# A change to a kernel

A Trainium2 kernel in Tile for eight cores. Each change is traced through the code before it is run; then its result is given, and at the end why.

## The inputs

From the reference program:

~~~python
kernel_name = 'mk_pixart_resid_d1_seqx_r4_7ef65d'
~~~

The reference program's inputs, by name, type and shape, before any split over the cores:

~~~text
x: bfloat16 [16, 128, 256]
ctx_1024: bfloat16 [16, 128, 256]
cond_1024: bfloat16 [16, 256]
L0_xcond_ln1_w: bfloat16 [256]
L0_xcond_ln1_b: bfloat16 [256]
L0_xcond_ln2_w: bfloat16 [256]
L0_xcond_ln2_b: bfloat16 [256]
L0_xcond_Wq: bfloat16 [1024, 256]
L0_xcond_Wkv: bfloat16 [2048, 256]
L0_xcond_Wo: bfloat16 [256, 1024]
L0_ffn_router_DE: bfloat16 [256, 8]
L0_ffn_w1_eDF: bfloat16 [8, 256, 704]
L0_ffn_w3_eDF: bfloat16 [8, 256, 704]
L0_ffn_w2_eFD: bfloat16 [8, 704, 256]
L0_ffn_ws1_DF: bfloat16 [256, 704]
L0_ffn_ws3_DF: bfloat16 [256, 704]
L0_ffn_ws2_FD: bfloat16 [704, 256]
~~~

## The kernel

This version passes the check below. Lines that stand in the diff are not repeated here, as marked.

~~~python
import numpy as np
import ml_dtypes
import concourse.bass as bass
import concourse.tile as tile
from concourse import mybir
from concourse.libnrt import PhysicalAddress, get_dma_mask_from_physical, logical_to_physical_core_id
F32 = mybir.dt.float32
# ... lines 8 to 13 stand in the diff
PSUM = bass.MemoryType.PSUM
ET = mybir.EngineType
B3 = ("core_a", "core_b", "hbm")
NF = 6
FT = 704 - 5 * 128
CAP = 64
def input_shard_spec():
    return {
        "x": (B3, None, None),
        "ctx_1024": (B3, None, None),
        "cond_1024": (B3, None),
    }
def kernel(tc: tile.TileContext, ins: dict, outs: list) -> None:
    nc = tc.nc
    x, ctx, cond = ins["x"], ins["ctx_1024"], ins["cond_1024"]
    out = outs[0]
    eye = np.eye(128, dtype=np.float32)
    ltri = np.triu(np.ones((128, 128), np.float32), 1)
    cb_np = np.concatenate([eye, ltri, np.ones((128, 128), np.float32), np.tile(np.arange(8) * CAP, (128, 1))], 1)
    cb_d = nc.inline_tensor(cb_np.astype(ml_dtypes.bfloat16), name="cb")
    cf_d = nc.inline_tensor(np.concatenate([eye, np.tile(np.arange(8, dtype=np.float32), (128, 1))], 1), name="cf")
    ci_d = nc.inline_tensor(np.tile(np.arange(8 * CAP), (128, 1)).astype(np.float16), name="ci")
# ... lines 36 to 46 stand in the diff
        cf = wp.tile([128, 136], F32, name="cf_s")
        ci = wp.tile([128, 8 * CAP], F16, name="ci_s")
        pvr = wp.tile([6, 256], BF, name="pvr")
        wq = wp.tile([128, 8, 256], BF, name="wq")
# ... lines 51 to 312 stand in the diff
                rank = arm.logical % 8
# ... lines 314 to 330 stand in the diff
~~~

## The check

Each version is built for the chip and then run in the instruction-level simulator with its race detector on. The run must end, and the outputs must be finite and agree with the reference within bounds. A version can fail by a data race, a semaphore race, a deadlock, NaN or inf, wrong values, a read of memory that it has not written, or a refusal by the build. The simulator fills memory that was never written with NaN and refuses most reads of bytes that still belong to an earlier tile. Tile gives a tile its slot at its first write; tiles of one tag take their slots in the order in which the code first writes them, while other ready work may be reordered; a deadlock over slots is found when the kernel is built. The race detector takes semaphore waits and drains, with what follows from them, as order. Queue order serves between TensorE's matmuls and transposes, except in the row-tile case below; on another engine it does not order a compute instruction's write after an earlier compute instruction's read, whatever the distance. It also counts as data races, when nothing orders them, two engines on one PSUM bank and 32-partition quadrant, reads included; two matmuls from different row tiles of one tiling mode into one bank and quadrant; and two Pool instructions in which different Q7 cores both read or both write the same 16 partitions, the cores being counted from each operand's start partition. A wait on an engine's compute instruction covers its earlier compute instructions. Most reads of SBUF or PSUM bytes last written under another tensor's name are refused, padding included.

## Change 1, to the kernel above

~~~diff
--- before.py
+++ after.py
@@ -8,6 +8,7 @@
 F16 = mybir.dt.float16
 BF = mybir.dt.bfloat16
 U32 = mybir.dt.uint32
+I32 = mybir.dt.int32
 ALU = mybir.AluOpType
 ACT = mybir.ActivationFunctionType
 AX = mybir.AxisListType
@@ -36,11 +37,10 @@
     with (
         tc.tile_pool(name="w", bufs=1) as wp,
         tc.tile_pool(name="sb", bufs=2) as sb,
+        tc.tile_pool(name="s3", bufs=4) as s3,
         tc.tile_pool(name="pa", bufs=2, space=PSUM) as pa,
         tc.tile_pool(name="pb", bufs=4, space=PSUM) as pb,
     ):
-        every = wp.tile([128, 8, 512], BF, name="every")
-        nc.gpsimd.memset(every[:], 0.0)
         xin = wp.tile([128, 2, 256], BF, name="xin")
         cin = wp.tile([128, 2, 256], BF, name="cin")
         cb = wp.tile([128, 392], BF, name="cb_s")
@@ -51,262 +51,387 @@
         wkv = wp.tile([128, 16, 256], BF, name="wkv")
         wo = wp.tile([128, 2, 1024], BF, name="wo")
         rt = wp.tile([128, 2, 8], BF, name="rt")
+        every = wp.tile([128, 8, 512], BF, name="every")
+        res = [wp.tile([128, 256], BF, name=f"res{b}") for b in range(2)]
         nc.sync.dma_start(out=xin[:], in_=x[:, :, :].rearrange("b p d -> p b d"))
         nc.scalar.dma_start(out=cb[:], in_=cb_d[:, :])
         nc.sync.dma_start(out=cin[:], in_=ctx[:, :, :].rearrange("b p d -> p b d"))
+        nc.scalar.dma_start(out=pvr[4:6, :], in_=cond[:, :])
         for i, n in enumerate(["ln1_w", "ln1_b", "ln2_w", "ln2_b"]):
-            nc.gpsimd.dma_start(out=pvr[i : i + 1, :], in_=ins["L0_xcond_" + n][:].rearrange("(o d) -> o d", o=1))
-        nc.gpsimd.dma_start(out=pvr[4:6, :], in_=cond[:, :])
-        nc.scalar.dma_start(out=wq[:], in_=ins["L0_xcond_Wq"][:, :].rearrange("(t p) d -> p t d", p=128))
+            nc.scalar.dma_start(out=pvr[i : i + 1, :], in_=ins["L0_xcond_" + n][:].rearrange("(o d) -> o d", o=1))
+        nc.sync.dma_start(out=wq[:], in_=ins["L0_xcond_Wq"][:, :].rearrange("(t p) d -> p t d", p=128))
         wkv_src = ins["L0_xcond_Wkv"][:, :].rearrange("(t p) d -> p t d", p=128)
         nc.sync.dma_start(out=wkv[:, 0:8, :], in_=wkv_src[:, 0:8, :])
         nc.sync.dma_start(out=wkv[:, 8:16, :], in_=wkv_src[:, 8:16, :])
-        nc.sync.dma_start(out=wo[:], in_=ins["L0_xcond_Wo"][:, :].rearrange("(t p) e -> p t e", p=128))
         nc.gpsimd.dma_start(out=rt[:], in_=ins["L0_ffn_router_DE"][:, :].rearrange("(t p) e -> p t e", p=128))
         nc.gpsimd.dma_start(out=cf[:], in_=cf_d[:, :])
         nc.gpsimd.dma_start(out=ci[:], in_=ci_d[:, :])
+        nc.sync.dma_start(out=wo[:], in_=ins["L0_xcond_Wo"][:, :].rearrange("(t p) e -> p t e", p=128))
         identb, ltb, onesb, e64 = cb[:, 0:128], cb[:, 128:256], cb[:, 256:384], cb[:, 384:392]
         identf, iota8 = cf[:, 0:128], cf[:, 128:136]
+        vv = nc.vector
+        wu = wp.tile([128, 128], BF, name="wu")
+        vv.memset(wu[:], 0.0)
+        mhalf = wp.tile([128, 2], F32, name="mhalf")
+        vv.memset(mhalf[:], -0.5)
+        va = wp.tile([128, 4, 16, 65], BF, name="va")
+        vv.memset(va[:, :, :, 64:65], 1.0)
         W1, W3, W2 = {}, {}, {}
         for e in [8, 0, 1, 2, 3, 4, 5, 6, 7]:
             w1 = wp.tile([128, 2, 768], BF, name=f"w1_{e}")
             w3 = wp.tile([128, 2, 768], BF, name=f"w3_{e}")
             w2 = wp.tile([128, NF, 256], BF, name=f"w2_{e}")
             if e < 8:
-                s1, s3, s2 = ins["L0_ffn_w1_eDF"][e], ins["L0_ffn_w3_eDF"][e], ins["L0_ffn_w2_eFD"][e]
+                s1, s3_, s2 = ins["L0_ffn_w1_eDF"][e], ins["L0_ffn_w3_eDF"][e], ins["L0_ffn_w2_eFD"][e]
             else:
-                s1, s3, s2 = ins["L0_ffn_ws1_DF"][:, :], ins["L0_ffn_ws3_DF"][:, :], ins["L0_ffn_ws2_FD"][:, :]
-            nc.gpsimd.memset(w1[:, :, 704:768], 0.0)
-            nc.gpsimd.memset(w3[:, :, 704:768], 0.0)
+                s1, s3_, s2 = ins["L0_ffn_ws1_DF"][:, :], ins["L0_ffn_ws3_DF"][:, :], ins["L0_ffn_ws2_FD"][:, :]
+            vv.memset(w1[:, :, 704:768], 0.0)
+            vv.memset(w3[:, :, 704:768], 0.0)
+            vv.memset(w2[64:128, 5, :], 0.0)
             nc.sync.dma_start(out=w1[:, :, 0:704], in_=s1.rearrange("(t p) f -> p t f", p=128))
-            nc.sync.dma_start(out=w3[:, :, 0:704], in_=s3.rearrange("(t p) f -> p t f", p=128))
+            nc.sync.dma_start(out=w3[:, :, 0:704], in_=s3_.rearrange("(t p) f -> p t f", p=128))
             nc.sync.dma_start(out=w2[:, 0:5, :], in_=s2[0:640, :].rearrange("(t p) d -> p t d", p=128))
             nc.sync.dma_start(out=w2[0:FT, 5, :], in_=s2[640:704, :])
             W1[e], W3[e], W2[e] = w1, w3, w2
         rtf = wp.tile([128, 2, 8], F32, name="rtf")
-        nc.vector.tensor_copy(rtf[:], rt[:])
-        mhalf = wp.tile([128, 2], F32, name="mhalf")
-        nc.vector.memset(mhalf[:], -0.5)
         lnf = wp.tile([128, 2, 6], F32, name="lnf")
         lsc = wp.tile([128, 2, 2], F32, name="lsc")
         lbi = wp.tile([128, 2, 2], F32, name="lbi")
-        pvp = pb.tile([128, 2, 6], BF, tag="pb", name="pvp")
-        for d in range(2):
-            nc.tensor.transpose(pvp[:, d, :], pvr[:, d * 128 : d * 128 + 128], identb[0:6, 0:6])
-        nc.vector.tensor_copy(lnf[:], pvp[:])
-        for b in range(2):
-            nc.vector.scalar_tensor_tensor(lsc[:, b, :], lnf[:, :, 4 + b], 1.0, lnf[:, :, 2], ALU.add, ALU.mult)
-            nc.vector.scalar_tensor_tensor(lbi[:, b, :], lnf[:, :, 4 + b], 1.0, lnf[:, :, 3], ALU.add, ALU.mult)
-            nc.vector.tensor_add(lbi[:, b, :], lbi[:, b, :], lnf[:, :, 4 + b])
         wqT = wp.tile([128, 2, 1024], BF, name="wqT")
         wkvT = wp.tile([128, 2, 2048], BF, name="wkvT")
         woT = wp.tile([128, 8, 256], BF, name="woT")
-        kvT = wp.tile([128, 2, 512], BF, name="kvT")
-        qT = wp.tile([128, 8, 256], BF, name="qT")
-        kT = wp.tile([128, 8, 512], BF, name="kT")
-        va = wp.tile([128, 4, 16, 65], BF, name="va")
-        nc.vector.memset(va[:, :, :, 64:65], 1.0)
-        x2 = wp.tile([128, 2, 256], F32, name="x2")
-        xn = wp.tile([128, 2, 256], BF, name="xn")
-        xnT = wp.tile([128, 2, 256], BF, name="xnT")
-        mask = wp.tile([128, 2, 8], BF, name="mask")
-        Dg = wp.tile([128, 2, 8 * CAP], BF, name="Dg")
-        DT = wp.tile([128, 2, 4, 128], BF, name="DT")
-        rcs = wp.tile([128, 2, 16], F32, name="rcs")
+        kvT = [wp.tile([128, 2, 256], BF, name=f"kvT{b}") for b in range(2)]
+        qT = [wp.tile([128, 8, 128], BF, name=f"qT{b}") for b in range(2)]
+        kT = [wp.tile([128, 8, 256], BF, name=f"kT{b}") for b in range(2)]
+        x2 = [wp.tile([128, 256], F32, name=f"x2_{b}") for b in range(2)]
+        xn = [wp.tile([128, 256], BF, name=f"xn{b}") for b in range(2)]
+        xnT = [wp.tile([128, 2, 128], BF, name=f"xnT{b}") for b in range(2)]
+        mask = [wp.tile([128, 8], BF, name=f"mask{b}") for b in range(2)]
+        Dg = [wp.tile([128, 8 * CAP], BF, name=f"Dg{b}") for b in range(2)]
+        DT = [wp.tile([128, 4, 128], BF, name=f"DT{b}") for b in range(2)]
+        on = [wp.tile([128, 16, 64], BF, name=f"on{b}") for b in range(2)]
+        rcs = wp.tile([128, 32], F32, name="rcs")
+        okc = wp.tile([128, 3], BF, name="okc")
+        vcopy, acopy = vv.tensor_copy, nc.scalar.copy
+        wue = wp.tile([128, 1], BF, name="wue")
         def transp(dst3, srcs, eng):
             p = pb.tile([128, 8, 128], BF, tag="pb", name="tp")
             for i, s in enumerate(srcs):
                 nc.tensor.transpose(p[:, i, :], s, identb)
             eng(dst3, p[:, 0 : len(srcs), :])
-        vcopy, acopy, anyc = nc.vector.tensor_copy, nc.scalar.copy, nc.any.tensor_copy
-        def ln_in(b):
-            mv = sb.tile([128, 2, 2], F32, name="mv")
-            for j, src in ((0, cin), (1, xin)):
-                st = sb.tile([128, 6], F32, name="st")
-                nc.vector.bn_stats(st[:], src[:, b, :])
-                nc.vector.bn_aggr(mv[:, j, :], st[:])
+        def rstd(mv, vals, cols):
             t = sb.tile([128, 2], F32, name="rst")
             r = sb.tile([128, 2], F32, name="r")
-            nc.vector.tensor_scalar(t[:, 0:1], mv[:, 0, 1:2], 1.0, 1e-5, ALU.mult, ALU.add)
-            nc.vector.tensor_scalar(t[:, 1:2], mv[:, 1, 1:2], 1.0 + 1e-5, 1e-10, ALU.mult, ALU.add)
-            nc.gpsimd.tensor_tensor(r[:], t[:], mhalf[:], ALU.pow)
-            for j, src in ((0, cin), (1, xin)):
-                n = sb.tile([128, 256], BF, name="n")
-                nc.vector.tensor_scalar(n[:], src[:, b, :], mv[:, j, 0:1], r[:, j : j + 1], ALU.subtract, ALU.mult)
-                p = pb.tile([128, 2, 128], BF, tag="pb", name="tpk")
+            for j, (mul, add) in enumerate(vals):
+                vv.tensor_scalar(t[:, j : j + 1], mv[:, j, 1:2], mul, add, ALU.mult, ALU.add)
+            nc.gpsimd.tensor_tensor(r[:, 0:cols], t[:, 0:cols], mhalf[:, 0:cols], ALU.pow)
+            return r
+        def ln_norm(b):
+            mv = sb.tile([128, 2, 2], F32, name="mv")
+            for j, src in ((1, xin), (0, cin)):
+                st = sb.tile([128, 6], F32, name="st")
+                vv.bn_stats(st[:], src[:, b, :])
+                vv.bn_aggr(mv[:, j, :], st[:])
+            r = rstd(mv, [(1.0, 1e-5), (1.0 + 1e-5, 1e-10)], 2)
+            ns = {}
+            for j, src in ((1, xin), (0, cin)):
+                n = s3.tile([128, 256], BF, name=f"n{j}")
+                vv.tensor_scalar(n[:], src[:, b, :], mv[:, j, 0:1], r[:, j : j + 1], ALU.subtract, ALU.mult)
+                ns[j] = n
+            return ns
+        def ln_T(b, ns):
+            p = pb.tile([128, 2, 2, 128], BF, tag="pb", name="tpk")
+            for j in (1, 0):
                 for d in range(2):
-                    nc.tensor.transpose(p[:, d, :], n[:, d * 128 : d * 128 + 128], identb)
+                    nc.tensor.transpose(p[:, d, j, :], ns[j][:, d * 128 : d * 128 + 128], identb)
+            for j in (1, 0):
                 for d in range(2):
                     sc = lnf[:, d, 0:1] if j == 0 else lsc[:, b, d : d + 1]
                     bi = lnf[:, d, 1:2] if j == 0 else lbi[:, b, d : d + 1]
-                    c0 = b * 256 + j * 128
-                    nc.vector.tensor_scalar(kvT[:, d, c0 : c0 + 128], p[:, d, :], sc, bi, ALU.mult, ALU.add)
-        def proj_q(b, eng):
-            lo = b * 256 + 128
-            for u in range(2):
-                p = pb.tile([128, 4, 128], F32, tag="pb", name="pq")
-                for i in range(4):
-                    t = u * 4 + i
-                    for d in range(2):
-                        nc.tensor.matmul(p[:, i, :], wqT[:, d, t * 128 : t * 128 + 128], kvT[:, d, lo : lo + 128], start=d == 0, stop=d == 1)
-                eng(qT[:, u * 4 : u * 4 + 4, b * 128 : b * 128 + 128], p[:])
-        def proj_k(b, eng):
-            for u in range(4):
-                p = pb.tile([128, 2, 256], F32, tag="pb", name="pk")
-                for i in range(2):
-                    t = u * 2 + i
-                    for d in range(2):
-                        nc.tensor.matmul(p[:, i, :], wkvT[:, d, t * 128 : t * 128 + 128], kvT[:, d, b * 256 : b * 256 + 256], start=d == 0, stop=d == 1)
-                eng(kT[:, u * 2 : u * 2 + 2, b * 256 : b * 256 + 256], p[:])
-        def proj_v(b, eng):
-            for c in (b * 2, b * 2 + 1):
-                for g in range(2):
-                    p = pb.tile([128, 512], F32, tag="pb", name="pv_")
-                    for d in range(2):
-                        nc.tensor.matmul(p[:], kvT[:, d, c * 128 : c * 128 + 128], wkvT[:, d, 1024 + g * 512 : 1536 + g * 512], start=d == 0, stop=d == 1)
-                    eng(va[:, c, g * 8 : g * 8 + 8, 0:64], p[:].rearrange("p (h f) -> p h f", f=64))
-        def attn(b):
-            on = sb.tile([128, 16, 64], BF, name="on")
-            for g in range(4):
-                ps = pa.tile([128, 2, 2, 2, 128], F32, tag="pa", name="ps")
-                for i in range(2):
-                    t = g * 2 + i
-                    for kt in range(2):
-                        for par in range(2):
-                            rows = slice(par * 64, par * 64 + 64)
-                            k0 = b * 256 + kt * 128
-                            nc.tensor.matmul(ps[:, par, i, kt, :], kT[rows, t, k0 : k0 + 128], qT[rows, t, b * 128 : b * 128 + 128], start=True, stop=True)
-                PT = sb.tile([128, 2, 2, 2, 128], BF, name="PT")
-                nc.scalar.activation(PT[:], ps[:], ACT.Exp, scale=0.125)
-                po = pb.tile([128, 4, 65], F32, tag="pb", name="po")
-                for h in range(4):
-                    for kt in range(2):
-                        nc.tensor.matmul(po[:, h, :], PT[:, h % 2, h // 2, kt, :], va[:, b * 2 + kt, g * 4 + h, :], start=kt == 0, stop=kt == 1)
-                rc = rcs[:, b, g * 4 : g * 4 + 4].unsqueeze(2)
-                nc.vector.reciprocal(rc, po[:, :, 64:65])
-                nc.vector.tensor_tensor(on[:, g * 4 : g * 4 + 4, :], po[:, :, 0:64], rc.broadcast_to([128, 4, 64]), ALU.mult)
-            return on
-        def post(b, on):
-            ot = sb.tile([128, 8, 128], BF, name="ot")
-            onf = on[:].rearrange("p h f -> p (h f)")
-            transp(ot[:], [onf[:, t * 128 : t * 128 + 128] for t in range(8)], vcopy)
+                    dst = kvT[b][:, d, j * 128 : j * 128 + 128]
+                    if d == 0:
+                        vv.tensor_scalar(dst, p[:, d, j, :], sc, bi, ALU.mult, ALU.add)
+                    else:
+                        nc.scalar.activation(dst, p[:, d, j, :], ACT.Identity, bias=bi, scale=sc)
+        def proj_q(b, u, eng):
+            p = pb.tile([128, 4, 128], F32, tag="pb", name="pq")
+            for i in range(4):
+                t = u * 4 + i
+                for d in range(2):
+                    nc.tensor.matmul(p[:, i, :], wqT[:, d, t * 128 : t * 128 + 128], kvT[b][:, d, 128:256], start=d == 0, stop=d == 1)
+            eng(qT[b][:, u * 4 : u * 4 + 4, :], p[:])
+        def proj_k(b, u, eng):
+            p = pb.tile([128, 2, 256], F32, tag="pb", name="pk")
+            for i in range(2):
+                t = u * 2 + i
+                for d in range(2):
+                    nc.tensor.matmul(p[:, i, :], wkvT[:, d, t * 128 : t * 128 + 128], kvT[b][:, d, :], start=d == 0, stop=d == 1)
+            eng(kT[b][:, u * 2 : u * 2 + 2, :], p[:])
+        def proj_v(b, j, g, eng):
+            p = pb.tile([128, 512], F32, tag="pb", name="pv_")
+            for d in range(2):
+                nc.tensor.matmul(p[:], kvT[b][:, d, j * 128 : j * 128 + 128], wkvT[:, d, 1024 + g * 512 : 1536 + g * 512], start=d == 0, stop=d == 1)
+            eng(va[:, b * 2 + j, g * 8 : g * 8 + 8, 0:64], p[:].rearrange("p (h f) -> p h f", f=64))
+        PTs = {}
+        def S(b, g):
+            ps = pa.tile([128, 2, 2, 2, 128], F32, tag="pa", name="ps")
+            for i in range(2):
+                t = g * 2 + i
+                for kt in range(2):
+                    for par in range(2):
+                        rows = slice(par * 64, par * 64 + 64)
+                        nc.tensor.matmul(ps[:, par, i, kt, :], kT[b][rows, t, kt * 128 : kt * 128 + 128], qT[b][rows, t, :], start=True, stop=True)
+            PT = s3.tile([128, 2, 2, 2, 128], BF, tag="PT", name="PT")
+            nc.scalar.activation(PT[:], ps[:], ACT.Exp, scale=0.125)
+            PTs[b, g] = PT
+        def AV(b, g):
+            PT = PTs.pop((b, g))
+            po = pb.tile([128, 4, 65], F32, tag="pb", name="po")
+            for h in range(4):
+                for kt in range(2):
+                    nc.tensor.matmul(po[:, h, :], PT[:, h % 2, h // 2, kt, :], va[:, b * 2 + kt, g * 4 + h, :], start=kt == 0, stop=kt == 1)
+            rc = rcs[:, b * 16 + g * 4 : b * 16 + g * 4 + 4].unsqueeze(2)
+            vv.reciprocal(rc, po[:, :, 64:65])
+            vv.tensor_tensor(on[b][:, g * 4 : g * 4 + 4, :], po[:, :, 0:64], rc.broadcast_to([128, 4, 64]), ALU.mult)
+        ots = {}
+        def on_T(b, half):
+            if half == 0:
+                ots[b] = sb.tile([128, 8, 128], BF, tag="ot", name="ot")
+            onf = on[b][:].rearrange("p h f -> p (h f)")
+            transp(ots[b][:, half * 4 : half * 4 + 4, :], [onf[:, t * 128 : t * 128 + 128] for t in range(half * 4, half * 4 + 4)], vcopy)
+        xfs = {}
+        def postA(b):
+            ot = ots[b]
             pw = pb.tile([128, 256], F32, tag="pb", name="pw")
             for t in range(8):
                 nc.tensor.matmul(pw[:], ot[:, t, :], woT[:, t, :], start=t == 0, stop=t == 7)
-            nc.vector.tensor_tensor(x2[:, b, :], pw[:], xin[:, b, :], ALU.add)
+            vv.tensor_tensor(x2[b][:], pw[:], xin[:, b, :], ALU.add)
             st = sb.tile([128, 6], F32, name="st")
-            nc.vector.bn_stats(st[:], x2[:, b, :])
-            mv = sb.tile([128, 2], F32, name="mv2")
-            nc.vector.bn_aggr(mv[:], st[:])
-            t = sb.tile([128, 1], F32, name="rst2")
-            r = sb.tile([128, 1], F32, name="r2")
-            nc.vector.tensor_scalar(t[:], mv[:, 1:2], 1e-5, None, ALU.add)
-            nc.gpsimd.tensor_tensor(r[:], t[:], mhalf[:, 0:1], ALU.pow)
-            xf = sb.tile([128, 256], F32, name="xf")
-            nc.vector.tensor_scalar(xf[:], x2[:, b, :], mv[:, 0:1], r[:], ALU.subtract, ALU.mult)
-            nc.gpsimd.tensor_copy(xn[:, b, :], xf[:])
-            xfT = sb.tile([128, 2, 128], F32, name="xfT")
+            vv.bn_stats(st[:], x2[b][:])
+            mv = sb.tile([128, 1, 2], F32, name="mv2")
+            vv.bn_aggr(mv[:, 0, :], st[:])
+            r = rstd(mv, [(1.0, 1e-5)], 1)
+            xf = sb.tile([128, 256], F32, tag="xf", name="xf")
+            vv.tensor_scalar(xf[:], x2[b][:], mv[:, 0, 0:1], r[:, 0:1], ALU.subtract, ALU.mult)
+            nc.gpsimd.tensor_copy(xn[b][:], xf[:])
+            xfs[b] = xf
+        xfTs = {}
+        def postB(b):
+            xf = xfs[b]
+            xfT = sb.tile([128, 2, 128], F32, tag="xfT", name="xfT")
             p = pb.tile([128, 2, 128], F32, tag="pb", name="tpf")
             for d in range(2):
                 nc.tensor.transpose(p[:, d, :], xf[:, d * 128 : d * 128 + 128], identf)
-            nc.vector.tensor_copy(xfT[:], p[:])
-            nc.scalar.copy(xnT[:, :, b * 128 : b * 128 + 128], p[:])
+            vv.tensor_copy(xfT[:], p[:])
+            nc.scalar.copy(xnT[b][:], p[:])
+            xfTs[b] = xfT
+        ixs, gts = {}, {}
+        def postC(b):
+            xfT = xfTs[b]
             pr = pb.tile([128, 8], F32, tag="pb", name="pr")
             for d in range(2):
                 nc.tensor.matmul(pr[:], xfT[:, d, :], rtf[:, d, :], start=d == 0, stop=d == 1)
-            sc = sb.tile([128, 8], F32, name="sc")
-            nc.vector.tensor_copy(sc[:], pr[:])
             m8 = sb.tile([128, 8], F32, name="m8")
-            nc.vector.max(m8[:], sc[:])
+            vv.max(m8[:], pr[:])
             ix = sb.tile([128, 8], U32, name="ix")
-            nc.vector.max_index(ix[:], m8[:], sc[:])
+            vv.max_index(ix[:], m8[:], pr[:])
             ixf = sb.tile([128, 1], F32, name="ixf")
-            nc.vector.tensor_copy(ixf[:], ix[:, 0:1])
-            nc.vector.tensor_scalar(mask[:, b, :], iota8, ixf[:], None, ALU.is_equal)
+            vv.tensor_copy(ixf[:], ix[:, 0:1])
+            vv.tensor_scalar(mask[b][:], iota8, ixf[:], None, ALU.is_equal)
             th = sb.tile([128, 1], F32, name="th")
             nc.scalar.activation(th[:], m8[:, 0:1], ACT.Tanh, scale=0.5)
             gt = sb.tile([128, 1], F32, name="gt")
-            nc.vector.tensor_scalar(gt[:], th[:], 0.5, 0.5, ALU.mult, ALU.add)
+            vv.tensor_scalar(gt[:], th[:], 0.5, 0.5, ALU.mult, ALU.add)
+            ixs[b], gts[b] = ixf, gt
+        def postD(b):
             pc = pb.tile([128, 8], F32, tag="pb", name="pc")
             nc.tensor.matmul(pc[:], onesb[0:1, :], e64[0:1, :], start=True, stop=False)
             if b == 1:
-                nc.tensor.matmul(pc[:], onesb, mask[:, 0, :], start=False, stop=False)
-            nc.tensor.matmul(pc[:], ltb, mask[:, b, :], start=False, stop=True)
+                nc.tensor.matmul(pc[:], onesb, mask[0][:], start=False, stop=False)
+            nc.tensor.matmul(pc[:], ltb, mask[b][:], start=False, stop=True)
             junk = sb.tile([128, 8], F32, name="junk")
             slot = sb.tile([128, 1], F32, name="slot")
-            nc.vector.scalar_tensor_tensor(junk[:], pc[:], 1.0, mask[:, b, :], ALU.mult, ALU.mult, accum_out=slot[:])
-            nc.vector.tensor_scalar(Dg[:, b, :], ci[:], slot[:], gt[:], ALU.is_equal, ALU.mult)
+            vv.scalar_tensor_tensor(junk[:], pc[:], 1.0, mask[b][:], ALU.mult, ALU.mult, accum_out=slot[:])
+            vv.tensor_scalar(Dg[b][:], ci[:], slot[:], gts[b][:], ALU.is_equal, ALU.mult)
+            pos = sb.tile([128, 1], F32, name="pos")
+            vv.scalar_tensor_tensor(pos[:], ixs[b][:], -float(CAP), slot[:], ALU.mult, ALU.add)
+            vv.tensor_scalar(okc[:, 1 + b : 2 + b], pos[:], float(CAP), None, ALU.is_lt)
+        def postE(b):
             p = pb.tile([128, 4, 128], BF, tag="pb", name="tpd")
             for q in range(4):
-                nc.tensor.transpose(p[:, q, :], Dg[:, b, q * 128 : q * 128 + 128], identb)
-            nc.vector.tensor_scalar(DT[:, b, :, :], p[:], 0.0, None, ALU.is_gt)
-        def swiglu(e, rhs, n, tag):
-            ph = pa.tile([128, 2, 512], F32, tag="pa", name="ph")
-            hT = sb.tile([128, NF, n], BF, name="hT" + tag)
-            cs = 512 // n
-            for c0 in range(0, NF, cs):
-                k = min(cs, NF - c0)
-                for j, W in ((0, W1[e]), (1, W3[e])):
+                nc.tensor.transpose(p[:, q, :], Dg[b][:, q * 128 : q * 128 + 128], identb)
+            vv.tensor_scalar(DT[b][:], p[:], 0.0, None, ALU.is_gt)
+        def h_shared(b):
+            hT = sb.tile([128, NF, 128], BF, tag="hTs", name="hTs")
+            for c0, k in ((0, 4), (4, 2)):
+                ph = pa.tile([128, 2, 512], F32, tag="pa", name="ph")
+                for j, W in ((0, W1[8]), (1, W3[8])):
                     for c in range(c0, c0 + k):
                         for d in range(2):
-                            nc.tensor.matmul(ph[:, j, (c - c0) * n : (c - c0 + 1) * n], W[:, d, c * 128 : c * 128 + 128], rhs(d), start=d == 0, stop=d == 1)
-                s = sb.tile([128, 512], BF, name="s")
-                nc.scalar.activation(s[:, 0 : k * n], ph[:, 0, 0 : k * n], ACT.Silu)
-                nc.vector.tensor_tensor(hT[:, c0 : c0 + k, :].rearrange("p c t -> p (c t)"), s[:, 0 : k * n], ph[:, 1, 0 : k * n], ALU.mult)
-                if c0 + k < NF:
-                    ph = pa.tile([128, 2, 512], F32, tag="pa", name="ph")
+                            nc.tensor.matmul(ph[:, j, (c - c0) * 128 : (c - c0 + 1) * 128], W[:, d, c * 128 : c * 128 + 128], xnT[b][:, d, :], start=d == 0, stop=d == 1)
+                s = s3.tile([128, 512], BF, tag="s", name="s")
+                nc.scalar.activation(s[:, 0 : k * 128], ph[:, 0, 0 : k * 128], ACT.Silu)
+                vv.tensor_tensor(hT[:, c0 : c0 + k, :].rearrange("p c t -> p (c t)"), s[:, 0 : k * 128], ph[:, 1, 0 : k * 128], ALU.mult)
             return hT
-        ln_in(0)
-        for d in range(2):
-            transp(wqT[:, d, :].rearrange("p (t f) -> p t f", f=128), [wq[:, t, d * 128 : d * 128 + 128] for t in range(8)], acopy)
-        for g in range(2):
-            for d in range(2):
-                transp(
-                    wkvT[:, d, g * 1024 : g * 1024 + 1024].rearrange("p (t f) -> p t f", f=128),
-                    [wkv[:, g * 8 + t, d * 128 : d * 128 + 128] for t in range(8)],
-                    acopy,
-                )
-        proj_q(0, vcopy)
-        proj_k(0, anyc)
-        proj_v(0, anyc)
-        ln_in(1)
-        on0 = attn(0)
-        proj_q(1, vcopy)
-        proj_k(1, vcopy)
-        proj_v(1, vcopy)
-        for d in range(2):
-            transp(woT[:, :, d * 128 : d * 128 + 128], [wo[:, d, t * 128 : t * 128 + 128] for t in range(8)], vcopy)
-        post(0, on0)
-        on1 = attn(1)
-        post(1, on1)
-        acc = [pb.tile([128, 256], F32, tag="pb", name=f"acc{b}") for b in range(2)]
-        for b in range(2):
-            hs = swiglu(8, lambda d: xnT[:, d, b * 128 : b * 128 + 128], 128, "s")
+        def w2_shared(b, hT):
             for c in range(NF):
-                m = 128 if c < 5 else FT
-                nc.tensor.matmul(acc[b][:], hs[0:m, c, :], W2[8][0:m, c, :], start=c == 0, stop=False)
-        xgT = wp.tile([128, 2, 8 * CAP], BF, name="xgT")
-        pg = pa.tile([128, 2, 512], F32, tag="pa", name="pg")
-        for d in range(2):
+                nc.tensor.matmul(acc[b][:], hT[:, c, :], W2[8][:, c, :], start=c == 0, stop=False)
+        def h_exp(e):
+            hT = sb.tile([128, NF, CAP], BF, name="hTr")
+            ph = pa.tile([128, 2, 512], F32, tag="pa", name="ph")
+            for j, W in ((0, W1[e]), (1, W3[e])):
+                for c in range(NF):
+                    for d in range(2):
+                        nc.tensor.matmul(ph[:, j, c * CAP : (c + 1) * CAP], W[:, d, c * 128 : c * 128 + 128], xgT[d][:, e * CAP : e * CAP + CAP], start=d == 0, stop=d == 1)
+            s = s3.tile([128, 512], BF, tag="s", name="s")
+            nc.scalar.activation(s[:, 0:384], ph[:, 0, 0:384], ACT.Silu)
+            vv.tensor_tensor(hT[:].rearrange("p c t -> p (c t)"), s[:, 0:384], ph[:, 1, 0:384], ALU.mult)
+            return hT
+        ops = {}
+        def w2_exp(e, hT):
+            q, i = e // 2, e % 2
+            if i == 0:
+                ops[q] = pb.tile([128, 2, 128], F32, tag="pb", name="oT")
+            for d in range(2):
+                for c in range(NF):
+                    nc.tensor.matmul(ops[q][:, d, i * CAP : i * CAP + CAP], W2[e][:, c, d * 128 : d * 128 + 128], hT[:, c, :], start=c == 0, stop=c == NF - 1)
+            if i == 1:
+                oTs = sb.tile([128, 2, 128], BF, tag="oTs", name="oTs")
+                vcopy(oTs[:], ops[q][:])
+                ops[q] = oTs
+        def scat(q):
+            oTs = ops[q]
+            p = pb.tile([128, 2, 128], BF, tag="pb", name="otp")
+            for d in range(2):
+                nc.tensor.transpose(p[:, d, :], oTs[:, d, :], identb)
+            o = sb.tile([128, 256], BF, tag="o", name="o")
+            vcopy(o[:], p[:].rearrange("p d t -> p (d t)"))
+            ops[q] = o
+        def scat2(q):
             for b in range(2):
-                nc.tensor.matmul(pg[:, d, :], xn[:, b, d * 128 : d * 128 + 128], Dg[:, b, :], start=b == 0, stop=b == 1)
-        nc.vector.tensor_copy(xgT[:, 0, :], pg[:, 0, :])
-        nc.scalar.copy(xgT[:, 1, :], pg[:, 1, :])
-        for q in range(4):
-            op = pb.tile([128, 256], F32, tag="pb", name="op")
-            for i in range(2):
-                e = q * 2 + i
-                hT = swiglu(e, lambda d: xgT[:, d, e * CAP : e * CAP + CAP], CAP, "r")
-                for c in range(NF):
-                    m = 128 if c < 5 else FT
-                    nc.tensor.matmul(op[i * 64 : i * 64 + 64, :], hT[0:m, c, :], W2[e][0:m, c, :], start=c == 0, stop=c == NF - 1)
-            os_ = sb.tile([128, 256], BF, name="os_")
-            nc.any.tensor_copy(os_[:], op[:])
+                nc.tensor.matmul(acc[b][:], DT[b][:, q, :], ops[q][:], start=False, stop=q == 3)
+        with tc.manual_schedule(engines={ET.PE, ET.Activation}):
+            pwu = pb.tile([128, 128], F32, tag="pb", name="pwu")
+            for i in range(24):
+                nc.tensor.matmul(pwu[:], wu[:], wu[:], start=True, stop=True)
+            nc.scalar.activation(wue[:], pwu[:, 0:1], ACT.Exp)
+            ns0 = ln_norm(0)
+            ns1 = ln_norm(1)
+            pvp = pb.tile([128, 2, 6], BF, tag="pb", name="pvp")
+            for d in range(2):
+                nc.tensor.transpose(pvp[:, d, :], pvr[:, d * 128 : d * 128 + 128], identb[0:6, 0:6])
+            vcopy(lnf[:], pvp[:])
             for b in range(2):
-                nc.tensor.matmul(acc[b][:], DT[:, b, q, :], os_[:], start=False, stop=q == 3)
-        res = wp.tile([128, 512], BF, name="res")
-        for b in range(2):
-            nc.vector.tensor_tensor(res[:, b * 256 : b * 256 + 256], acc[b][:], x2[:, b, :], ALU.add)
+                vv.scalar_tensor_tensor(lsc[:, b, :], lnf[:, :, 4 + b], 1.0, lnf[:, :, 2], ALU.add, ALU.mult)
+                vv.scalar_tensor_tensor(lbi[:, b, :], lnf[:, :, 4 + b], 1.0, lnf[:, :, 3], ALU.add, ALU.mult)
+                vv.tensor_add(lbi[:, b, :], lbi[:, b, :], lnf[:, :, 4 + b])
+            def wT(dst, src, t0, c0, engs):
+                for d in range(2):
+                    transp(dst[:, d, c0 : c0 + 1024].rearrange("p (t f) -> p t f", f=128), [src[:, t0 + t, d * 128 : d * 128 + 128] for t in range(8)], engs[d])
+            wT(wqT, wq, 0, 0, (acopy, vcopy))
+            ln_T(0, ns0)
+            wT(wkvT, wkv, 0, 0, (acopy, vcopy))
+            proj_q(0, 0, acopy)
+            proj_k(0, 0, vcopy)
+            S(0, 0)
+            proj_k(0, 1, vcopy)
+            proj_q(0, 1, vcopy)
+            S(0, 1)
+            wT(wkvT, wkv, 8, 1024, (vcopy, vcopy))
+            ln_T(1, ns1)
+            proj_k(0, 2, vcopy)
+            proj_k(0, 3, acopy)
+            S(0, 2)
+            for j in range(2):
+                for g in range(2):
+                    proj_v(0, j, g, vcopy)
+            S(0, 3)
+            AV(0, 0)
+            proj_q(1, 0, acopy)
+            AV(0, 1)
+            proj_k(1, 0, vcopy)
+            S(1, 0)
+            AV(0, 2)
+            proj_k(1, 1, acopy)
+            AV(0, 3)
+            vcopy(rtf[:], rt[:])
+            S(1, 1)
+            on_T(0, 0)
+            proj_q(1, 1, vcopy)
+            proj_k(1, 2, vcopy)
+            for d in range(2):
+                transp(woT[:, :, d * 128 : d * 128 + 128], [wo[:, d, t * 128 : t * 128 + 128] for t in range(8)], vcopy)
+            S(1, 2)
+            proj_k(1, 3, vcopy)
+            on_T(0, 1)
+            S(1, 3)
+            proj_v(1, 0, 0, vcopy)
+            postA(0)
+            proj_v(1, 1, 0, acopy)
+            AV(1, 0)
+            proj_v(1, 0, 1, acopy)
+            proj_v(1, 1, 1, acopy)
+            AV(1, 1)
+            AV(1, 2)
+            on_T(1, 0)
+            postB(0)
+            AV(1, 3)
+            postC(0)
+            on_T(1, 1)
+            postA(1)
+            acc = [None, None]
+            hs0 = h_shared(0)
+            postD(0)
+            postB(1)
+            postC(1)
+            postE(0)
+            hs1 = h_shared(1)
+            postD(1)
+            acc[0] = pb.tile([128, 256], F32, tag="pb", name="acc0")
+            w2_shared(0, hs0)
+            xgT = [wp.tile([128, 8 * CAP], BF, name=f"xgT{d}") for d in range(2)]
+            pg = pa.tile([128, 2, 512], F32, tag="pa", name="pg")
+            for d in range(2):
+                for b in range(2):
+                    nc.tensor.matmul(pg[:, d, :], xn[b][:, d * 128 : d * 128 + 128], Dg[b][:], start=b == 0, stop=b == 1)
+            vcopy(xgT[0][:], pg[:, 0, :])
+            acopy(xgT[1][:], pg[:, 1, :])
+            postE(1)
+            gd = sb.tile([128, 32], F32, name="gd")
+            gcnt = sb.tile([128, 1], F32, name="gcnt")
+            vv.tensor_scalar(gd[:], rcs[:], 1e-25, None, ALU.is_ge)
+            gj = sb.tile([128, 32], F32, name="gj")
+            vv.scalar_tensor_tensor(gj[:], rcs[:], 1e25, gd[:], ALU.is_le, ALU.mult, accum_out=gcnt[:])
+            vcopy(okc[:, 0:1], gcnt[:])
+            pk_ = pb.tile([128, 3], F32, tag="pb", name="pk_")
+            nc.tensor.matmul(pk_[:], onesb, okc[:], start=True, stop=True)
+            tot = sb.tile([128, 1], F32, name="tot")
+            vv.tensor_reduce(tot[:], pk_[:], axis=AX.X, op=ALU.add)
+            bad = wp.tile([128, 1], I32, name="bad")
+            vv.tensor_scalar(bad[:], tot[:], 4352.0, None, ALU.not_equal)
+            acc[1] = pb.tile([128, 256], F32, tag="pb", name="acc1")
+            w2_shared(1, hs1)
+            hp = None
+            for e in range(8):
+                h = h_exp(e)
+                if e % 2 == 0 and e:
+                    w2_exp(e - 1, hp)
+                elif e:
+                    if e > 1:
+                        scat(e // 2 - 1)
+                    w2_exp(e - 1, hp)
+                    if e > 1:
+                        scat2(e // 2 - 1)
+                hp = h
+            w2_exp(7, hp)
+            scat(3)
+            scat2(3)
+            nc.gpsimd.memset(every[:], 0.0)
+            for b in range(2):
+                vv.tensor_tensor(res[b][:], acc[b][:], x2[b][:], ALU.add)
+        bv = nc.values_load(bad[0:1, 0:1], min_val=0, max_val=1, skip_runtime_bounds_check_because="is_not_equal writes 0 or 1")
+        with tc.If(bv, preferred_fallthrough_block=False):
+            fallback(tc, sb, s3, pa, pb, xin, qT, kT, va, woT, rtf, iota8, identb, identf, mhalf, W1, W3, W2, x2, xn, xnT, on, res)
         with tc.collective(replica_groups=[list(range(8))], shared_outs=[every[:]], sems=1) as cc:
             (recv,) = cc.sems
             for arm in tc.SwitchCoreId([ET.Pool], n=128):
@@ -314,17 +439,121 @@
                 root = logical_to_physical_core_id(arm.logical - rank, arm.node_id_4)
                 pa_ = PhysicalAddress.from_phys(root, node_id=arm.node_id_4)
                 if rank:
-                    cc.remote_dma(
-                        every[:, rank, :], res[:], remote_sem=recv, pid=pa_.pnc, routing_id=pa_.rid,
-                        dma_engine_mask=get_dma_mask_from_physical(int(arm), root),
-                    )
+                    for b in range(2):
+                        cc.remote_dma(
+                            every[:, rank, b * 256 : b * 256 + 256], res[b][:], remote_sem=recv, pid=pa_.pnc, routing_id=pa_.rid,
+                            dma_engine_mask=get_dma_mask_from_physical(int(arm), root),
+                        )
                 else:
                     n = 0
                     for r in range(1, 8):
                         src = logical_to_physical_core_id(arm.logical + r, arm.node_id_4)
-                        n += bin(get_dma_mask_from_physical(src, root)).count("1")
+                        n += 2 * bin(get_dma_mask_from_physical(src, root)).count("1")
                     cc.wait_entry_barrier(synchronizes=[every[:]])
                     cc.wait_inc(recv, n, acquire=[every[:]])
         dst = out[:, :, :].rearrange("(r b) p d -> p r b d", b=2)
-        nc.sync.dma_start(out=dst[:, 0:1], in_=res[:].rearrange("p (r b d) -> p r b d", r=1, b=2))
+        for b in range(2):
+            nc.scalar.dma_start(out=dst[:, 0, b, :], in_=res[b][:])
         nc.sync.dma_start(out=dst[:, 1:8], in_=every[:, 1:8, :].rearrange("p r (b d) -> p r b d", b=2))
+def fallback(tc, sb, s3, pa, pb, xin, qT, kT, va, woT, rtf, iota8, identb, identf, mhalf, W1, W3, W2, x2, xn, xnT, on, res):
+    nc = tc.nc
+    vv = nc.vector
+    gm = [sb.tile([128, 8], F32, name=f"f_gm{b}") for b in range(2)]
+    for b in range(2):
+        for g in range(4):
+            ps = pa.tile([128, 2, 2, 256], F32, tag="pa", name="f_ps")
+            for i in range(2):
+                for par in range(2):
+                    t = g * 2 + i
+                    rows = slice(par * 64, par * 64 + 64)
+                    nc.tensor.matmul(ps[:, par, i, :], qT[b][rows, t, :], kT[b][rows, t, :], start=True, stop=True)
+            nm = sb.tile([128, 2, 2], F32, name="f_nm")
+            vv.tensor_reduce(nm[:], ps[:], axis=AX.X, op=ALU.max)
+            nm2 = sb.tile([128, 2, 2], F32, name="f_nm2")
+            vv.tensor_scalar(nm2[:], nm[:], -0.125, None, ALU.mult)
+            P = s3.tile([128, 4, 256], BF, tag="PT", name="f_P")
+            for i in range(2):
+                for par in range(2):
+                    nc.scalar.activation(P[:, i * 2 + par, :], ps[:, par, i, :], ACT.Exp, bias=nm2[:, par, i : i + 1], scale=0.125)
+            pt = pb.tile([128, 8, 128], BF, tag="pb", name="f_pt")
+            for h in range(4):
+                for kt in range(2):
+                    nc.tensor.transpose(pt[:, h * 2 + kt, :], P[:, h, kt * 128 : kt * 128 + 128], identb)
+            PT = s3.tile([128, 8, 128], BF, tag="PT", name="f_PT")
+            vv.tensor_copy(PT[:], pt[:])
+            po = pb.tile([128, 4, 65], F32, tag="pb", name="f_po")
+            for h in range(4):
+                for kt in range(2):
+                    nc.tensor.matmul(po[:, h, :], PT[:, h * 2 + kt, :], va[:, b * 2 + kt, g * 4 + h, :], start=kt == 0, stop=kt == 1)
+            rc = sb.tile([128, 4, 1], F32, name="f_rc")
+            vv.reciprocal(rc[:], po[:, :, 64:65])
+            vv.tensor_tensor(on[b][:, g * 4 : g * 4 + 4, :], po[:, :, 0:64], rc[:].broadcast_to([128, 4, 64]), ALU.mult)
+        onf = on[b][:].rearrange("p h f -> p (h f)")
+        p = pb.tile([128, 8, 128], BF, tag="pb", name="f_tp")
+        for t in range(8):
+            nc.tensor.transpose(p[:, t, :], onf[:, t * 128 : t * 128 + 128], identb)
+        ot = sb.tile([128, 8, 128], BF, tag="ot", name="f_ot")
+        vv.tensor_copy(ot[:], p[:])
+        pw = pb.tile([128, 256], F32, tag="pb", name="f_pw")
+        for t in range(8):
+            nc.tensor.matmul(pw[:], ot[:, t, :], woT[:, t, :], start=t == 0, stop=t == 7)
+        vv.tensor_tensor(x2[b][:], pw[:], xin[:, b, :], ALU.add)
+        st = sb.tile([128, 6], F32, name="f_st")
+        vv.bn_stats(st[:], x2[b][:])
+        mv = sb.tile([128, 2], F32, name="f_mv")
+        vv.bn_aggr(mv[:], st[:])
+        t_ = sb.tile([128, 1], F32, name="f_t")
+        r = sb.tile([128, 1], F32, name="f_r")
+        vv.tensor_scalar(t_[:], mv[:, 1:2], 1e-5, None, ALU.add)
+        nc.gpsimd.tensor_tensor(r[:], t_[:], mhalf[:, 0:1], ALU.pow)
+        xf = sb.tile([128, 256], F32, tag="xf", name="f_xf")
+        vv.tensor_scalar(xf[:], x2[b][:], mv[:, 0:1], r[:], ALU.subtract, ALU.mult)
+        vv.tensor_copy(xn[b][:], xf[:])
+        p = pb.tile([128, 2, 128], F32, tag="pb", name="f_tpf")
+        for d in range(2):
+            nc.tensor.transpose(p[:, d, :], xf[:, d * 128 : d * 128 + 128], identf)
+        xfT = sb.tile([128, 2, 128], F32, tag="xfT", name="f_xfT")
+        vv.tensor_copy(xfT[:], p[:])
+        vv.tensor_copy(xnT[b][:], p[:])
+        pr = pb.tile([128, 8], F32, tag="pb", name="f_pr")
+        for d in range(2):
+            nc.tensor.matmul(pr[:], xfT[:, d, :], rtf[:, d, :], start=d == 0, stop=d == 1)
+        m8 = sb.tile([128, 8], F32, name="f_m8")
+        vv.max(m8[:], pr[:])
+        ix = sb.tile([128, 8], U32, name="f_ix")
+        vv.max_index(ix[:], m8[:], pr[:])
+        ixf = sb.tile([128, 1], F32, name="f_ixf")
+        vv.tensor_copy(ixf[:], ix[:, 0:1])
+        th = sb.tile([128, 1], F32, name="f_th")
+        nc.scalar.activation(th[:], m8[:, 0:1], ACT.Tanh, scale=0.5)
+        gt = sb.tile([128, 1], F32, name="f_gt")
+        vv.tensor_scalar(gt[:], th[:], 0.5, 0.5, ALU.mult, ALU.add)
+        vv.tensor_scalar(gm[b][:], iota8, ixf[:], gt[:], ALU.is_equal, ALU.mult)
+    for e in [8] + list(range(8)):
+        for b in range(2):
+            if e == 8:
+                xg = xnT[b]
+            else:
+                g_ = sb.tile([128, 256], BF, tag="o", name="f_g")
+                vv.tensor_scalar(g_[:], xn[b][:], gm[b][:, e : e + 1], None, ALU.mult)
+                p = pb.tile([128, 2, 128], BF, tag="pb", name="f_tpg")
+                for d in range(2):
+                    nc.tensor.transpose(p[:, d, :], g_[:, d * 128 : d * 128 + 128], identb)
+                xg = sb.tile([128, 2, 128], BF, tag="oTs", name="f_xg")
+                vv.tensor_copy(xg[:], p[:])
+            hT = sb.tile([128, NF, 128], BF, tag="hTs", name="f_hT")
+            for c0, k in ((0, 4), (4, 2)):
+                ph = pa.tile([128, 2, 512], F32, tag="pa", name="f_ph")
+                for j, W in ((0, W1[e]), (1, W3[e])):
+                    for c in range(c0, c0 + k):
+                        for d in range(2):
+                            nc.tensor.matmul(ph[:, j, (c - c0) * 128 : (c - c0 + 1) * 128], W[:, d, c * 128 : c * 128 + 128], xg[:, d, :], start=d == 0, stop=d == 1)
+                s = s3.tile([128, 512], BF, tag="s", name="f_s")
+                nc.scalar.activation(s[:, 0 : k * 128], ph[:, 0, 0 : k * 128], ACT.Silu)
+                vv.tensor_tensor(hT[:, c0 : c0 + k, :].rearrange("p c t -> p (c t)"), s[:, 0 : k * 128], ph[:, 1, 0 : k * 128], ALU.mult)
+            pf = pb.tile([128, 256], F32, tag="pb", name="f_pf")
+            for c in range(NF):
+                nc.tensor.matmul(pf[:], hT[:, c, :], W2[e][:, c, :], start=c == 0, stop=c == NF - 1)
+            vv.tensor_add(x2[b][:], x2[b][:], pf[:])
+    for b in range(2):
+        vv.tensor_copy(res[b][:], x2[b][:])
~~~

### Trace

1. Hunks in order.
- Header: adds `I32`.
- Pools: adds `s3` with four buffers. `every` moves down, and its memset moves to the end of the main block on Pool.
- Loads: queues change, and `w2[64:128, 5, :]` is newly zeroed.
- Tiles: `kvT`, `qT`, `kT`, `x2`, `xn`, `xnT`, `mask`, `Dg`, `DT`, `on`, `res` and `xgT` become lists. `okc`, `wu` and `wue` are new.
- Helpers: LN, projections, `S`/`AV`, `postA` to `postE`, the shared and expert FFN, `oT` held transposed, and `scat`/`scat2`.
- Order: PE and Activation fall under `manual_schedule`.
- Guard: `bad`, `values_load` and `tc.If` around `fallback`.
- Collective: two remote DMAs per non-root rank with a doubled count, and two output DMAs for `res`.

2. PSUM size. `ps` is 2·2·2·128 fp32 = 4096 B, two banks, so `pa` takes four banks. `pb` takes four more. `tp`, with 8·128 bf16, is 2048 B, and `pq`, `pk` and `pv_` are 2048 B. `oT` is 1024 B. All eight banks are used and none is exceeded.

3. SBUF size. The nine experts take 9·9216 = 82944 B. `every` 8192, raw `wq`/`wkv`/`wo` 16384 and their transposes 16384 bring 123904. `kvT` 2048, `qT` 4096, `kT` 8192 and `va` 8320 bring 146560. The per-batch tiles, `on`, `xgT` and `res` add 15360, and inputs and constants about 5.5 KB, giving near 167.5 KB. `s3` adds 4096 (`n0`, `n1`) + 8192 (`PT`) + 4096 (`s`) = 16384. `sb` adds about 15 KB of large tiles and 3 KB of small ones. The total is near 202000 B against about 212,800 B, a margin of more than 5 KiB.

4. Do `pb` slots deadlock, given that PE follows code order? Until `acc[0]`, each `pb` tile is drained by a copy written directly after its matmuls. `acc[0]` is first written in `w2_shared(0)`, then `tpd` and `pk_` come and go, then `acc[1]`. At e=1, `w2_exp(0)` writes `oT` for q=0: three held. At e=2, `w2_exp(1)` ends it and `vcopy(oTs[:], ops[q][:])` frees it. At e=3, `scat(0)` takes `otp`, then `w2_exp(2)` takes the next `oT`: four at most, and the copy of `otp` needs no later PE work. e=5 and e=7 repeat this. At the end `w2_exp(7)`, `scat(3)` and `scat2(3)` run with two held besides. No cycle forms.

5. `pa` and the SBUF tags. `PT` has four slots. `S(0,0)` to `S(0,3)` fill them before `AV(0,0)`, `S(1,0)` follows `AV(0,1)`, `S(1,1)` is coded after `AV(0,3)`, and `S(1,3)` makes four live. `hTs` holds `hs0` and `hs1` in two slots. `hTr` holds `h` and `hp`; the tile before was consumed by `w2_exp(e-2)` in the previous trip. `xf`, `xfT`, `ot`, `ixf` and `gt` have one tile per batch. `oTs` and `o` are consumed before a third is needed. `ph` and `pg` drain at once, so slot use closes.

6. Do two engines meet in one bank? In `ln_T`, d=0 is read by VectorE and d=1 by ScalarE from the 1024 B tile `tpk`, which is one bank. The Trainium skill's PSUM page makes even read against read a collision. Both accesses are to one tile, and Tile serializes same-bank pairs of different engines within a tensor. `postB` has the same shape of access to `tpf` and the same ordering. In `ph` and `pg`, the two readers use separate banks.

7. Row tiles. In `S`, `par` selects rows 0–63 or 64–127, and its PSUM stride is 2·2·128 = 512 fp32, a full bank. The fallback's `ps[:, par, i, :]` also strides 2·256 = 512. The two row tiles therefore write different banks.

8. Accumulation bits. `oT` holds four groups (i, d) in one bank, but each runs c=0 to 5 without another between. A later `start` clears bits only, and finished data stays. `acc[b]` opens with `start=c == 0` alone in its bank and receives `start=False` from `scat2`, with `stop` at q=3. Groups for `oT` and `otp` between lie in other banks. The open sum survives.

9. Is the sixth F chunk defined over 128 rows? `w1` and `w3` columns 704:768 are zero, so `hT` rows 64–127 at c=5 are silu(0)·0 = 0. `w2[64:128, 5, :]` is memset and rows 0:64 are loaded by DMA. The product reads no NaN.

10. Expert layout. `w2_exp` computes W2ᵀ·hT: 128 features by 64 slots, placed at `i * CAP`. `scat` transposes each half to 128 slots by 128 features, in order d. `DT[b][:, q, :]` is slots by tokens, so the final matmul gives tokens by features. The gate enters through `Dg` at the gather, as before.

11. LN pairs. j=0 is `cin` with (1, 1e-5), and j=1 is `xin` with (1+1e-5, 1e-10), matching the removed lines. In `postA` only column 0 of `t` is written and `t[:, 0:cols]` reads one column. `ln_T` places j at `j * 128`, and `proj_q` reads 128:256, the x part. `ACT.Identity` with fp32 per-partition bias and scale is legal on ScalarE.

12. `postC`: `vv.max(m8[:], pr[:])` and `max_index` take PSUM directly, one PSUM tensor each; values are fp32 in both, so the match is exact.

13. Guard. `rcs` is filled by eight `AV` calls at `b * 16 + g * 4`, 32 columns. `gd` and `gj` give 32 when all are in range. `okc` holds 32, 1 and 1, exact in bf16. `onesb` sums 128·34 = 4352, which equals the constant, so `bad` is 0 for ordinary data. `pos` is slot − 64·index, below 64 unless an expert overflows. Could `1e25` or `1e-25` leave fp32? Both are normal values.

14. Fallback if taken. Q stationary against K moving gives queries by 256 keys, the max over X gives [128,2,2], and `P` is indexed `i * 2 + par` = head h. It reuses tags with equal or smaller sizes, and its PSUM tiles are transient. `acc` is free after `res`. It rewrites `x2` and then `res`, which Tile orders against the earlier reads. How `values_load` behaves inside the builder is not shown by the printed lines.

15. Collective. Each non-root rank sends two DMAs, one per 256 columns, each counted by its mask bits; `n += 2 * bin(...)` matches, and the wait is for the whole sum. Could a late memset of `every` erase arrivals? `shared_outs=[every[:]]` puts it before peers write. Non-root cores output their zeroed `every`, which is written. `res[b]` is only read afterwards.

16. Engine rules. Pool reads no PSUM: `xn` comes from `xf` in SBUF, and `pow` uses SBUF operands. VectorE's SBUF pairs all start at partition 0, and the lone start at 64 is a memset output. PSUM writes by VectorE or ScalarE do not occur.

17. Weighing. No step ends in a fault. The riskiest access is the split read of `tpk` by two engines, closed by Tile's same-bank serialization; the next is the runtime branch, whose count closes at 4352. The forecast is that it should pass, with residual doubt about the build of the `tc.If` body and the manual schedule.

Verdict before the run: it passes the check (chance of passing: 77 in 100).

### Result

The version passed the check.

## Why change 1 passed

A near version deadlocked:

~~~text
concourse.bass_interp.DeadlockException: Deadlock detected!
Tile PT_679 (needed by I-680, InstActivation from kernel.py::185) is waiting for a slot of tag 'PT' (without tag= or offset=, a tile's tag is its name) of pool 's3' (bufs=3); all of that tag's slots are held by PT_562, PT_602, PT_656.
If the tiles on a line above must be live at the same time, raise bufs= for their tag or give some of them another tag.
Core 0, ins I-709, InstTensorCopy from kernel.py::174 deadlocked waiting for instruction I-680, InstActivation from kernel.py::185 to start in instruction I-709
[cut]
~~~

From that version to this one:

~~~diff
--- before.py
+++ after.py
@@ -38,5 +38,5 @@
         tc.tile_pool(name="w", bufs=1) as wp,
         tc.tile_pool(name="sb", bufs=2) as sb,
-        tc.tile_pool(name="s3", bufs=3) as s3,
+        tc.tile_pool(name="s3", bufs=4) as s3,
         tc.tile_pool(name="pa", bufs=2, space=PSUM) as pa,
         tc.tile_pool(name="pb", bufs=4, space=PSUM) as pb,
~~~

The tightest point is the `PT` tag. `S(b, g)` allocates a `PT`, and only `AV(b, g)` releases it. For batch 1 the order is `S(1, 0)`, `S(1, 1)`, `S(1, 2)`, `S(1, 3)`, then `proj_v(1, 0, 0, vcopy)`, `postA(0)`, `proj_v(1, 1, 0, acopy)`, `AV(1, 0)`. Four tiles are live together, and `tc.tile_pool(name="s3", bufs=4)` gives exactly four.

With `bufs=3` the message shows PT_679 waiting while PT_562, PT_602 and PT_656 hold all the slots; these are likely the tiles of `S(1, 3)` and of `S(1, 0)` to `S(1, 2)`. The waiting I-680 is an activation, likely the Exp. Queued behind it is I-709, a copy, likely the `acopy` of `proj_v(1, 1, 0, acopy)`. `AV(1, 0)` reads that copy's half of `va`, so it cannot run and release a slot. `manual_schedule(engines={ET.PE, ET.Activation})` keeps the copy behind the Exp.

Batch 0 also has four live before `AV(0, 0)`, but all its `proj_v` copies use `vcopy` and precede `S(0, 3)`, so three slots would likely have sufficed there.

The deciding rule comes from the code and the message: where the order of an engine is fixed by hand, the live tiles of a tag must fit its slots when their release depends on a later instruction of the waiting queue.

On a chip. No chip run of this version is shown, and a pass in the simulator leaves that open.

The trace in hindsight. Step 5 decided it: "`S(1,3)` makes four live", which recounts to four against four slots. It counted slots but did not follow the `acopy` into `va`, the link that would close a cycle at three. Step 14 left `values_load` open, and step 17 kept doubt about building the `tc.If` body and the manual schedule. The result settles that both build and pass in the simulator; it does not show that the fallback's body was executed.

To carry over. Where the order of an engine is fixed by hand, count the live tiles of each tag at its peak, and check whether the instruction that frees a slot needs a result queued behind the one waiting for that slot.
